# A change to a kernel

A Trainium2 kernel in raw Bass. Each change is traced through the code before it is run; then its result is given, and at the end why.

## The inputs

From the reference program:

~~~python
kernel_name = 'mk_gnn_preln_d2_gnn_r32_e559c8'
~~~

The reference program's inputs, by name, type and shape:

~~~text
x: float32 [512, 1024]
src: int32 [8192]
dst: int32 [8192]
edge_weight: float32 [8192]
L0_gnn_W_hh: float32 [2048, 1024]
L0_gnn_b_hh: float32 [1024]
L0_gnn_W_oo: float32 [2048, 1024]
L0_gnn_b_oo: float32 [1024]
L0_gnn_W_ho: float32 [2048, 1024]
L0_gnn_b_ho: float32 [1024]
L0_gnn_W_a: float32 [1024, 1]
L0_gnn_b_a: float32 [1]
L0_gnn_W_hn: float32 [2048, 1024]
L0_gnn_b_hn: float32 [1024]
L0_gnn_W_on: float32 [2048, 1024]
L0_gnn_b_on: float32 [1024]
L1_gnn_W: float32 [1024, 1024]
L1_gnn_b: float32 [1024]
~~~

## The kernel

This version passes the check below. Parts that the changes do not touch are left out, as marked.

~~~python
from contextlib import ExitStack
import concourse.bass as bass
from concourse import mybir
from concourse.alu_op_type import AluOpType as ALU
ACT = mybir.ActivationFunctionType
AX = mybir.AxisListType
F32, F32R, BF16, F16 = mybir.dt.float32, mybir.dt.float32r, mybir.dt.bfloat16, mybir.dt.float16
F8, U8, I32 = mybir.dt.float8e4, mybir.dt.uint8, mybir.dt.int32
P = 128
EPS = 1e-5
TINY = 1e-30
BIG = float(2 ** 20)
MARK = 64.0
MARK_F8 = 2.0
SPAN = 40
HEAD = 5
TILE_HH, TILE_OO = 2, 12
BLOCK_H = 1
def tile_order(T):
    first = 16
    runs = [(0, first, T - first)]
    runs.append((T - first, TILE_OO, first - TILE_OO))
    runs.append((T - TILE_OO, TILE_HH, TILE_OO - TILE_HH))
    runs.append((T - TILE_HH, 0, TILE_HH))
    return runs
class Step:
    def __init__(self, eng, sem):
        self.eng, self.sem, self.n = eng, sem, 0
    def __call__(self, ins):
        self.n += 1
        ins.then_inc(self.sem, 1)
        self.eng.wait_ge(self.sem, self.n)
def build(nc, x, src, dst, edge_w, W_hh, b_hh, W_oo, b_oo, W_ho, b_ho, W_a, b_a, W_hn, b_hn, W_on, b_on,
          W_1, b_1, out):
    N, D = x.shape
    E = src.shape[0]
    B, K, T = N // P, D // P, E // P
    H = D // 2
    CT = 8
    NC = T // CT
    CE = CT * P
    RUNS = tile_order(T)
    TE = T - TILE_HH
# ... lines 44 to 52 stand in the diff
    def split_no(c):
        return c if c < RAW[0] else c - len(RAW)
# ... lines 55 to 69 stand in the diff
    with ExitStack() as ctx:
        place = [(nc.sbuf_base + 31) // 32 * 32]
        size = {F32: 4, F32R: 4, I32: 4, BF16: 2, F16: 2, U8: 1}
        def sb(name, shape, dt, over=None):
            n = size[dt]
            for d in shape[1:]:
                n *= d
            at = place[0] if over is None else over
            t = nc.alloc_sbuf_tensor_at(name, shape, dt, offset=at)
            if over is None:
                place[0] += (n + 31) // 32 * 32
                assert place[0] <= nc.sbuf_usable_end, (name, place[0])
            return t, at
        def sem(name):
            return ctx.enter_context(nc.semaphore(name))
        banks = ctx.enter_context(nc.psum_tensor("banks", [P, 8 * H], F32))
        bank = [banks[:, i * H:(i + 1) * H] for i in range(8)]
        xf, at = sb("xf", [P, B, D], F32)
        STAGE = 8
        stage, _ = sb("stage", [P, STAGE, H], F32, over=at)
        SLOTS = 4
        w_raw, at = sb("w_raw", [P, SLOTS, D], F32)
# ... lines 92 to 101 stand in the diff
        hf, _ = sb("hf", [P, B, D], F32, over=at + 2 * B * D * 4)
        adjwT, _ = sb("adjwT", [P, B, N], F32, over=at + 3 * B * D * 4)
        ROWS, REPS = 5, 4
        rows, at = sb("rows", [P, ROWS, 2, D], F32)
# ... lines 106 to 117 stand in the diff
        masked, _ = sb("masked", [P, CE], U8)
        lift, at = sb("lift", [P, CE], F32)
        lift_at = at
        tally, _ = sb("tally", [P, E // 2], U8, over=at)
        ids_row, _ = sb("ids_row", [T, 2, P], I32, over=at)
        ids_rowf, _ = sb("ids_rowf", [T, 3, P], F32, over=at + 2 * P * 4)
        me, _ = sb("me", [P, T], F32, over=at + 3 * T * 4)
        rest, _ = sb("rest", [P, T], F32, over=at + CE * 4 - T * 4)
        e_col, _ = sb("e_col", [P, T, 4], BF16)
        dst_q, _ = sb("dst_q", [P, T], F16)
        fold_m, _ = sb("fold_m", [3 * SPAN, SPAN], F32)
        ident, _ = sb("ident", [P, P], F32)
        node_all, _ = sb("node_all", [P, SPANS * SPAN], F16)
        node_no = node_all[:, 0:N]
        zeros, _ = sb("zeros", [P, P], BF16)
        ids_f, _ = sb("ids_f", [P, 3, T], F32)
        ids_i, _ = sb("ids_i", [P, 2, T], I32)
        node_id, _ = sb("node_id", [P, B], F32)
        span_end, _ = sb("span_end", [P, 4 * SPANS], BF16)
        tile_lo, _ = sb("tile_lo", [T, 2], F32)
        tile_row, _ = sb("tile_row", [1, 2 * T], F32, over=lift_at + 6 * P * 4)
        WORDS = -(-SPANS // 2)
        q_row, _ = sb("q_row", [1, T], F32, over=lift_at)
        span_row, _ = sb("span_row", [1, 6, 2 * WORDS], F32, over=lift_at + T * 4)
        in_reach = [sb(f"in_reach{r}", [1, SPANS, T], F16, over=rows_at + (ROWS - 2) * 2 * D * 4 + r * SPANS * T * 2)[0] for r in range(2)]
        pair_word, _ = sb("pair_word", [1, WORDS], I32)
        w_col, _ = sb("w_col", [P, T, 4], BF16)
        part16, _ = sb("part16", [P, T], BF16)
        logit, at = sb("logit", [P, T], F32)
        ex, _ = sb("ex", [P, T], F32, over=at)
        lb, _ = sb("lb", [P, T], F32)
        lifted, _ = sb("lifted", [P, 2, 32], F32)
        liftT, _ = sb("liftT", [P, 2, 32], F32)
        ba_rep, _ = sb("ba_rep", [P, 1], F32)
        ones_f, _ = sb("ones_f", [P, 1], F32)
        nhalf, _ = sb("nhalf", [P, B], F32)
        stats, _ = sb("stats", [P, B, 2, 6], F32)
        mv, _ = sb("mv", [P, B, 2], F32)
        veps, _ = sb("veps", [P, B], F32)
        rstd, _ = sb("rstd", [P, B], F32)
        count, _ = sb("count", [P, B, 2], F32)
        cmax, _ = sb("cmax", [P, B, NC], F32)
        deg_in, _ = sb("deg_in", [P, B], F32)
        deg_out, _ = sb("deg_out", [P, B], F32)
        wsum, _ = sb("wsum", [P, B], F32)
        by_row, _ = sb("by_row", [3 * SPAN, 2, SPANS], F32)
        by_span, _ = sb("by_span", [SPANS, 2, SPAN], F32, over=lift_at + 1024)
        sums, _ = sb("sums", [P, B, 4], F32)
        den, _ = sb("den", [P, B], F32)
        w_out, _ = sb("w_out", [P, B], F32)
        f_dst, _ = sb("f_dst", [P, B], F32)
        f_src, _ = sb("f_src", [P, B], F32)
        rden, _ = sb("rden", [P, B], F32)
        mx, _ = sb("mx", [P, B], F32)
        mrest, _ = sb("mrest", [P, B], F32)
        mpart, _ = sb("mpart", [P, B, 3], BF16)
        table = [[nc.dram_tensor(f"table{k}{s}", [N, D], F32, kind="Internal").ap() for s in range(2)]
                 for k in range(3)]
        h_row = nc.dram_tensor("h_row", [N, D], F32, kind="Internal").ap()
        sum_row = [nc.dram_tensor(f"sum_row{r}", [SPANS, SPAN], F32, kind="Internal").ap() for r in range(2)]
        lift_row = nc.dram_tensor("lift_row", [NC, CT, P], F32, kind="Internal").ap()
        h_out = sem("h_out"); hh_in = [[sem(f"hh_in{side}{r}") for r in range(TILE_HH)] for side in range(2)]; hhT_ready = sem("hhT_ready"); hh_raw_done = sem("hh_raw_done"); fT_raw_done = sem("fT_raw_done"); hh_logits = sem("hh_logits"); h_back = sem("h_back")
# ... lines 180 to 183 left out
        w_in = [sem(f"w_in{s}") for s in range(SLOTS)]
        stored = [sem(f"stored{s}") for s in range(STAGE)]
        row_in = [sem(f"row_in{s}") for s in range(ROWS)]
        hi_done = sem("hi_done"); lo_done = sem("lo_done"); chunk_used = sem("chunk_used")
        bank_done = sem("bank_done"); evac = sem("evac")
# ... lines 189 to 194 left out
        lift_ready = sem("lift_ready"); lift_out = sem("lift_out"); last_out = sem("last_out"); lift_in = sem("lift_in"); lift_full = sem("lift_full"); max_done = sem("max_done")
        head_made = sem("head_made"); tail_made = sem("tail_made"); span_ready = sem("span_ready"); span_full = sem("span_full"); span_out = sem("span_out"); folded = sem("folded"); deg_done = sem("deg_done"); src_made = sem("src_made"); own_act = sem("act_step");
        sums_out = sem("sums_out"); rows_summed = sem("rows_summed"); rows_kept = sem("rows_kept"); rows_out = [sem(f"rows_out{r}") for r in range(2)]; wsum_in = sem("wsum_in"); den_in = sem("den_in"); den_kept = sem("den_kept"); rden_ready = sem("rden_ready"); fdst_ready = sem("fdst_ready"); adjwT_ready = sem("adjwT_ready")
        wsum_ready = sem("wsum_ready"); wdeg_ready = sem("wdeg_ready"); fac_ready = sem("fac_ready")
        mpart_ready = sem("mpart_ready"); me_done = sem("me_done"); arg_ready = sem("arg_ready"); ex_ready = sem("ex_ready")
        adjT_hi_done = sem("adjT_hi_done"); adjT_lo_done = sem("adjT_lo_done")
        hn_hi_done = sem("hn_hi_done"); hn_lo_done = sem("hn_lo_done")
        z_done = sem("z_done"); top_biased = sem("top_biased"); x_again = sem("x_again")
        x2_step = sem("x2_step"); t_ready = sem("t_ready"); out_ready = sem("out_ready")
# ... lines 204 to 210 stand in the diff
                if j in (1, 7):
                    eng.wait_ge(chunk_used, first + (K if j == 1 else 2 * K))
# ... lines 213 to 222 stand in the diff
                eng.wait_ge(bank_done, before + j + 1)
        EDGES_BY = [0] * C_BOT
        for c in range(20, C_BOT):
            if c < 28:
                n = 2 * (c - 19)
            elif c < 32:
                n = 16 + c - 27
            elif c < 36:
                n = 20 + 2 * (c - 31)
            elif c < 44:
                n = 28 + 13 * (c - 35) // 8
            elif c < 52:
                n = 41 + 5 * (c - 43) // 8
            else:
                n = 46 + 16 * (c - 51) // 12
            EDGES_BY[c] = n
        LIFT_AFTER = (24, 28, 33, 38, 43, 53, 59)
# ... lines 240 to 247 stand in the diff
        def send_lift(eng, c):
            eng.wait_ge(lift_ready, c + 1)
            for a in range(0, P, 32):
                eng.dma_start(lift_row[c, :, a:a + 32], liftT[a:a + CT, c % 2, :]).then_inc(
                    lift_out if c < NC - 1 else last_out, 16)
        def fetch_lift(eng, c):
            eng.wait_ge(*((lift_out, 16 * 4 * (c + 1)) if c < NC - 1 else (last_out, 16 * 4)))
            eng.wait_ge(count_done, 2 * B)
            if c >= 1:
                eng.wait_ge(max_done, B * c)
            eng.dma_start(lift[:, :], lift_row[c].rearrange("t p -> (t p)").partition_broadcast(P)).then_inc(lift_in, 16)
        def dst_rep_load(eng, c):
            i0 = c * CT
            for p0, t0, n in RUNS:
                a, z = max(i0, p0), min(i0 + CT, p0 + n)
                if a < z:
                    t = t0 + a - p0
                    eng.dma_start(dst_rep[:, c % REPS, (a - i0) * P:(z - i0) * P],
# ... lines 266 to 268 left out
        def span_code(eng, words, n):
            sp = n % SPANS
            word, low = words[sp // 2], 12 * (sp % 2)
            if n < SPANS:
                code = (word >> low) & 4095
                return eng.snap(code & 63), eng.snap(code >> 6)
            return eng.snap((word >> low) & 63), eng.snap((word >> (low + 6)) & 63)
        def eng_first(eng, first):
# ... lines 277 to 283 left out
        def _(sp):
            for b in range(B):
                sp.dma_start(xf[:, b, :], x[b * P:(b + 1) * P, :]).then_inc(x_in[b], 16)
            def load(c):
                if c - SLOTS in RAW:
                    sp.wait_ge(chunk_used, c - SLOTS + 1)
                elif c >= SLOTS:
                    sp.wait_ge(lo_done, split_no(c - SLOTS) + 1)
                sp.dma_start(w_raw[:, c % SLOTS, :], chunk_rows(c)).then_inc(w_in[c % SLOTS], 16)
            def load_bias(n, vec):
                sp.dma_start(bias[:, n % 2, :], vec.partition_broadcast(P)).then_inc(bias_in[n % 2], 16)
            LEAD = 7
            for c in range(SLOTS):
                load(c)
            sp.dma_start(wa_rep[:, :], W_a.rearrange("d o -> (d o)").partition_broadcast(P)).then_inc(wa_in, 16)
            sp.dma_start(ba_rep[:, :], b_a.partition_broadcast(P)).then_inc(wa_in, 16)
            load_bias(0, b_ho)
            load_bias(1, b_oo)
            sp.wait_ge(h_ready, B)
            sp.dma_start(h_row.rearrange("(b p) d -> p b d", p=P), xf[:, :, :]).then_inc(h_out, 16)
            for c in range(SLOTS, K + LEAD):
                load(c)
            for u in range(UNITS):
                for j in range(8):
                    e = 8 * u + j
                    sp.wait_ge(evac, e + 1)
                    m, n = j // 2, j % 2
                    sp.dma_start(table[u // 2][u % 2][m * P:(m + 1) * P, n * H:(n + 1) * H],
                                 stage[:, e % STAGE, :]).then_inc(stored[e % STAGE], 16)
# ... lines 313 to 322 stand in the diff
                send_lift(sp, c)
                fetch_lift(sp, c)
            load_bias(3, b_on)
            sp.wait_ge(hh_logits, TILE_HH)
            load_bias(4, b_hn)
            sp.wait_ge(me_done, 1)
            sp.dma_start(hf[:, :, :], h_row.rearrange("(b p) d -> p b d", p=P)).then_inc(h_back, 16)
            sp.wait_ge(hn_lo_done, B)
            for c in range(C_BOT + SLOTS, C_BOT + K):
                load(c)
            sp.wait_ge(top_biased, B)
            load_bias(5, b_1)
            for b in range(B):
                sp.dma_start(hf[:, b, :], x[b * P:(b + 1) * P, :]).then_inc(x_again, 16)
            for c in range(C_BOT + K, C_END):
                load(c)
            for j in range(8):
                m, n = j // 2, j % 2
                sp.wait_ge(out_ready, j + 1)
                sp.dma_start(out[m * P:(m + 1) * P, n * H:(n + 1) * H], out_stage[:, j, :]).then_inc(out_stored, 16)
            sp.wait_ge(out_stored, 16 * 8)
        @block.gpsimd
        def _(pool):
            pool.memset(ident[:, :], 0.0).then_inc(consts2, 1)
            pool.iota(node_all[:, :], [[1, SPANS * SPAN]], base=0, channel_multiplier=0,
                      allow_small_or_imprecise_dtypes=True).then_inc(consts, 1)
            pool.iota(node_id[:, :], [[P, B]], base=0, channel_multiplier=1,
# ... lines 350 to 354 left out
            for p in range(3):
                pool.wait_ge(consts2, 2 + p)
                pool.affine_select(out=fold_m[:, :], in_=fold_m[:, :], compare_op=ALU.not_equal, fill=1.0, base=-p * SPAN,
                                   pattern=[[-1, SPAN]], channel_multiplier=1).then_inc(consts2, 1)
# ... lines 359 to 369 left out
            def fetch(i, sides=range(2)):
                kind, slot = kind_of(i), i % ROWS
                if i >= ROWS:
                    pool.wait_ge(edge_done, i - ROWS + 1)
                for side in sides:
                    pool.indirect_dma_start(out=rows[:, slot, side, :], out_offset=None, in_=table[kind][side],
                                            in_offset=bass.IndirectOffsetOnAxis(ap=ids_i[:, side, i:i + 1], axis=0)
                                            ).then_inc(row_in[slot], 16)
# ... lines 378 to 380 left out
            for r in range(REPS, NC):
                pool.wait_ge(member_done, r - REPS + 1)
# ... lines 383 to 390 left out
            for side in range(2):
                for r in range(TILE_HH):
                    i = TE + r
                    pool.indirect_dma_start(out=h_edge[:, side, r, :], out_offset=None, in_=h_row,
                                            in_offset=bass.IndirectOffsetOnAxis(ap=ids_i[:, side, i:i + 1], axis=0)
                                            ).then_inc(hh_in[side][r], 16)
# ... lines 397 to 412 left out
        def _(act):
            def hi(c):
                n = split_no(c)
                act.wait_ge(w_in[c % SLOTS], 16 * (c // SLOTS + 1))
                if n >= 4:
                    act.wait_ge(chunk_used, chunk_of(n - 4) + 1)
                act.activation(w_hi[:, n % 4, :], w_raw[:, c % SLOTS, :], ACT.Copy).then_inc(hi_done, 1)
# ... lines 420 to 433 left out
            act.activation(ids_f[:, :, :], bank[K - 1][:, 0:3 * T].rearrange("p (a t) -> p a t", a=3), ACT.Copy
                           ).then_inc(ids_kept, 1)
            act.activation(tile_row[:, :], bank[K - 1][0:1, 3 * T:5 * T], ACT.Copy).then_inc(ids_kept, 1)
            for f in range(K):
                act.wait_ge(hT_ready, f + 1)
                act.activation(fT_hi[:, f, :], bank[f][:, :], ACT.Copy).then_inc(fT_hi_done, 1)
            hi(2)
            for c in range(REPS):
                dst_rep_load(act, c)
            hi(3)
            def evacuate(u):
                if u == 0:
                    act.wait_ge(h_out, 16)
                for j in range(8):
# ... lines 448 to 451 left out
                    act.activation(stage[:, e % STAGE, :], bank[j][:, :], ACT.Copy).then_inc(evac, 1)
            def count_nodes(half, b):
                act.wait_ge(member_done, (half + 1) * NC // 2)
                if half or b:
                    act.wait_ge(count_done, half * B + b)
                act.activation(tally[:, :], member[:, b, half * (E // 2):(half + 1) * (E // 2)], ACT.Copy,
                               accum_out=count[:, b, half:half + 1]).then_inc(count_done, 1)
# ... lines 459 to 466 stand in the diff
                    act.wait_ge(chunk_used, 2 * K)
                else:
                    act.wait_ge(src_made, n)
# ... lines 470 to 476 stand in the diff
                                   scale=-1.0).then_inc(own_act, 1)
                act.wait_ge(own_act, 2 * n + 2)
                both = pick_src[:, 2 * pair:2 * pair + 2, :]
                act.activation(both, both.bitcast(F16), ACT.Relu, bias=ones_f[:, 0:1], scale=-1.0).then_inc(src_made, 1)
            def keep_span(n):
# ... lines 482 to 484 left out
                act.activation(span_sum[n % 2][0:3 * SPAN, :], bank[4 + n % 2][0:3 * SPAN, :], ACT.Copy,
                               accum_out=by_row[:, n // SPANS, n % SPANS:n % SPANS + 1]).then_inc(span_out, 1)
            def keep_top(banks):
                for j in banks:
                    m, n = j // 2, j % 2
                    bank_ready(act, TOP, j)
                    act.activation(xf[:, m, n * H:(n + 1) * H], bank[j][:, :], ACT.Copy).then_inc(evac, 1)
            def keep_rows(r):
                act.wait_ge(rows_summed, r + 1)
                act.activation(by_span[:, r, :], bank[7][0:SPANS, 4 * P - (r + 1) * SPAN:4 * P - r * SPAN], ACT.Copy).then_inc(rows_kept, 1)
# ... lines 495 to 511 stand in the diff
                    hi(c)
                if c == 3 * K + 3:
                    evacuate(2)
# ... lines 515 to 518 left out
                if FIRST_SRC <= c < FIRST_SRC + EARLY_SRC:
                    pick(c - FIRST_SRC)
                if c in sends:
                    send_lift(act, sends[c])
                if c in fetches:
# ... lines 524 to 544 stand in the diff
                    b = n // 2
                    act.activation(hn_hi[:, b, :], hf[:, b, :], ACT.Copy).then_inc(hn_hi_done, 1)
            act.wait_ge(folded, 2 * SPANS)
            for s in range(B):
                act.activation(adjT_hi[:, s, :], bank[s][:, :], ACT.Copy).then_inc(adjT_hi_done, 1)
            keep_rows(1)
            for c in range(C_BOT, C_BOT + 4):
                hi(c)
            for f in range(K):
                act.wait_ge(z_done, f + 1)
                act.activation(fT_hi[:, f, :], bank[f][:, :], ACT.Copy).then_inc(fT_hi_done, 1)
            for c in range(C_BOT + 4, C_L1):
                hi(c)
            act.wait_ge(adjwT_ready, B)
            for s in range(B):
                act.activation(adjT_hi[:, s, :], adjwT[:, s, :], ACT.Copy).then_inc(adjT_hi_done, 1)
# ... lines 561 to 565 left out
            for f in range(K):
                act.wait_ge(z_done, K + f + 1)
                act.activation(fT_hi[:, f, :], bank[f][:, :], ACT.Copy).then_inc(fT_hi_done, 1)
# ... lines 569 to 571 left out
        def _(dve):
# ... lines 573 to 591 left out
            def lo(c):
                n = split_no(c)
                dve.wait_ge(hi_done, n + 1)
                if n >= 4:
                    dve.wait_ge(chunk_used, chunk_of(n - 4) + 1)
# ... lines 597 to 635 left out
            def span_words():
                reach, other = in_reach
                lo_end, hi_end, first, last, extra, code = (span_row[:, k, 0:SPANS] for k in range(6))
# ... lines 639 to 670 left out
            def lift_chunk(c):
                a, z = c * CT, (c + 1) * CT
                dve.wait_ge(edge_done, min(z, TE))
                if c == NC - 1:
                    dve.wait_ge(hh_logits, TILE_HH)
# ... lines 676 to 688 left out
            def chunk_max(c):
                if c in BY_PE:
                    dve.wait_ge(lift_full, c - 2)
                    b0 = BY_PE[c][1]
                    lifts_of = banks[:, b0 * H:(b0 + 2) * H]
# ... lines 694 to 696 left out
                for b in range(B):
                    if c or b:
                        dve.wait_ge(max_done, B * c + b)
                    dve.tensor_tensor_reduce(masked[:, :], lifts_of, member[:, b, c * CE:(c + 1) * CE], 1.0 / MARK, 0.0,
                                             ALU.mult, ALU.max, cmax[:, b, c:c + 1]).then_inc(max_done, 1)
            def evacuate(u):
                kind = u // 2
                dve.wait_ge(bias_in[kind % 2], 16 * (kind // 2 + 1))
                for j in range(8):
# ... lines 706 to 709 left out
                    dve.tensor_tensor(stage[:, e % STAGE, :], bank[j][:, :], bias[:, kind % 2, n * H:(n + 1) * H],
                                      ALU.add).then_inc(evac, 1)
# ... lines 712 to 714 left out
            step(dve.memset(lifted[:, :, :], 0.0))
            dve.wait_ge(wa_in, 32)
            def whole_features(k):
                dve.wait_ge(chunk_used, K + k + 2)
# ... lines 719 to 725 stand in the diff
                nodes = node_all[:, sp * SPAN:(sp + 1) * SPAN]
                head = pick_dst[slot][:, 0:HEAD, :, :]
                at_head = bass.ds(eng_first(dve, first), HEAD)
                dve.tensor_tensor(head[:, :, 2, :], nodes[:, None, :].broadcast_to([P, HEAD, SPAN]),
                                  dst_q[:, at_head, None].broadcast_to([P, HEAD, SPAN]), ALU.is_equal).then_inc(head_made, 1)
                with dve.Fori(0, extra + 1) as i:
                    q, at_pick = tile_no(dve, first + HEAD + i), tile_no(dve, i + HEAD)
                    dve.tensor_tensor(pick_dst[slot][:, bass.ds(at_pick, 1), 2, :], nodes[:, None, :],
                                      dst_q[:, bass.ds(q, 1), None].broadcast_to([P, 1, SPAN]), ALU.is_equal)
                dve.memset(span_end[:, 2 * n:2 * n + 1], 0.0).then_inc(tail_made, 1)
                dve.wait_ge(head_made, n + 1)
                dve.tensor_tensor(head, head[:, :, 2:3, :].broadcast_to([P, HEAD, 3, SPAN]),
                                  col[:, at_head, 1:4, None].broadcast_to([P, HEAD, 3, SPAN]), ALU.mult)
                dve.wait_ge(tail_made, n + 1)
                with dve.Fori(0, extra + 1) as i:
                    q, at_pick = tile_no(dve, first + HEAD + i), tile_no(dve, i + HEAD)
                    dve.tensor_tensor(pick_dst[slot][:, bass.ds(at_pick, 1), :, :],
                                      pick_dst[slot][:, bass.ds(at_pick, 1), 2:3, :].broadcast_to([P, 1, 3, SPAN]),
                                      col[:, bass.ds(q, 1), 1:4, None].broadcast_to([P, 1, 3, SPAN]), ALU.mult)
                dve.memset(span_end[:, 2 * n + 1:2 * n + 2], 0.0).then_inc(span_ready, 1)
            def hh_edges():
                dve.wait_ge(bias_in[0], 32)
# ... lines 748 to 754 stand in the diff
                                             accum_out=logit[:, TE + r:TE + r + 1]).then_inc(hh_logits, 1)
            lifts = {after: c for c, after in enumerate(LIFT_AFTER)}
            maxes = {after: c for c, after in enumerate(MAX_AFTER)}
            done = 0
            for c in range(4, C_BOT):
                if c not in RAW:
                    lo(c)
# ... lines 762 to 771 stand in the diff
                if c == 8:
                    split3(w_col, ids_f[:, 2, :])
                    for i0, t0, n in RUNS:
                        dve.tensor_copy(dst_q[:, t0:t0 + n], ids_f[:, 1, i0:i0 + n])
                    step(dve.memset(w_col[:, :, 0:1], 1.0))
# ... lines 777 to 793 left out
            def maxima():
                dve.wait_ge(max_done, B * NC)
# ... lines 796 to 803 left out
                        step(dve.tensor_tensor(mrest[:, :], left[:, :], mpart[:, :, k], ALU.subtract))
                        left = mrest
            def exponents():
                dve.wait_ge(me_done, 1)
# ... lines 808 to 814 stand in the diff
                    maxima()
                if n == ME_DVE:
                    exponents()
                if n == PARTS:
# ... lines 819 to 824 left out
            def top_bias(m):
                if m == 0:
                    dve.wait_ge(evac, 8 * UNITS + 8)
# ... lines 828 to 830 left out
            for n in range(SPANS):
                spread(SPANS + n, e_col)
# ... lines 833 to 836 left out
            def out_sums():
                dve.wait_ge(sums_out, 1)
                step(dve.tensor_scalar(deg_out[:, :], sums[:, :, 0], 1.0, None, ALU.max))
                step(dve.tensor_reduce(mrest[:, :], sums[:, :, 1:4], AX.X, ALU.add))
# ... lines 841 to 924 left out
        def _(pe):
            pe.wait_ge(consts, 6)
            for b in range(B):
# ... lines 928 to 935 left out
                for f in range(K - 1):
                    ins = pe.transpose(bank[f][:, b * P:(b + 1) * P], xf[:, b, f * P:(f + 1) * P], ident[:, :])
# ... lines 938 to 940 left out
            for b in range(B):
                ins = pe.transpose(bank[K - 1][:, b * P:(b + 1) * P], xf[:, b, (K - 1) * P:K * P], ident[:, :])
            ins.then_inc(hT_ready, 1)
            def chunk(c, k, slot, banks, evac_wait, first=None):
                pe.wait_ge(lo_done, split_no(c) + 1)
                for j in banks:
                    if first is not None and k == 0:
                        pe.wait_ge(fT_lo_done, first + j + 1)
                    if k == 0 and evac_wait is not None:
                        pe.wait_ge(evac, evac_wait + (j + 1))
                    m, n = j // 2, j % 2
                    for p, (a, b) in enumerate(AB):
                        ins = pe.matmul(bank[j][:, :], fT[a][:, k, m * P:(m + 1) * P],
                                        wS[b][:, slot, n * H:(n + 1) * H],
                                        start=(k == 0 and p == 0), stop=(k == K - 1 and p == 2))
                    if k == K - 1 and j != banks[-1]:
                        ins.then_inc(bank_done, 1)
                ins.then_inc(chunk_used, 1)
            ALL = range(8)
            for k in range(K):
                chunk(k, k, k % 4, ALL, None, first=0)
            for k in range(K):
                chunk(K + k, k, k % 4, ALL, 0)
            def spread_lifts(after):
                for c in BY_PE:
# ... lines 966 to 987 stand in the diff
                                    start=(k == 0), stop=(k == K - 1))
                    if k == K - 1 and j != banks[-1]:
                        ins.then_inc(bank_done, 1)
                ins.then_inc(chunk_used, 1)
            for u in range(2, UNITS):
# ... lines 993 to 1024 stand in the diff
                side, c = k // K, C_HH + k
                pe.wait_ge(hh_raw_done, side * (K // 2) + (k % K) // 2 + 1)
# ... lines 1027 to 1038 stand in the diff
                    pe.matmul(regions, zeros[:, :], node_no[:, 0:4 * B], start=True, stop=True)
                for q in tiles:
                    for s in range(B):
                        pe.matmul(bank[6][:, 4 * s:4 * s + 4], pick_src[:, q, s * P:(s + 1) * P], w_col[:, q, :],
                                  start=False, stop=True, skip_group_check=True)
                if closes:
# ... lines 1045 to 1055 stand in the diff
                                     start=opens, stop=True, skip_group_check=True)
                for j in range(HEAD - 1):
                    product(pick_dst[slot][:, j:j + 1, :, :], first + j, j == 0)
                with pe.Fori(0, extra + 1) as i:
                    product(pick_dst[slot][:, bass.ds(tile_no(pe, i + (HEAD - 1)), 1), :, :], first + (HEAD - 1) + i)
                product(pick_dst[slot][:, bass.ds(tile_no(pe, extra + HEAD), 1), :, :], first + extra + HEAD).then_inc(span_full, 1)
            def fold_span(n):
# ... lines 1063 to 1069 stand in the diff
                    ins = pe.matmul(bank[s][:, sp * SPAN:sp * SPAN + width(sp)],
                                    span_sum[n % 2][0:3 * SPAN, s * P:(s + 1) * P], fold_m[:, 0:width(sp)],
                                    start=True, stop=True)
                ins.then_inc(folded, 1)
                if sp == SPANS - 1:
                    r = n // SPANS
                    if r == 0:
# ... lines 1077 to 1103 stand in the diff
                    pe.wait_ge(adjT_lo_done, n_adj + (s + 1 if i == 0 or n_adj == 0 else B))
                    pe.wait_ge(hn_lo_done, n_hn + i + 1)
                    for f in range(K):
                        if i == 0 and first_layer and f == K - 1:
# ... lines 1108 to 1112 left out
                        for p, (a, b) in enumerate(AB):
                            ins = pe.matmul(bank[f][:, :], hn[a][:, s, f * P:(f + 1) * P], adjT[b][:, s, :],
# ... lines 1115 to 1117 left out
            def products(c0, blocks, first=None):
                banks = range(2 * blocks[0], 2 * blocks[-1] + 2)
                for k in range(K // 2):
                    chunk(c0 + k, k, k % 4, banks, None, first)
                for m in blocks:
                    for k in range(K // 2, K):
                        if m == blocks[0]:
                            pe.wait_ge(lo_done, split_no(c0 + k) + 1)
                        for n in range(2):
                            for p, (a, b) in enumerate(AB):
                                ins = pe.matmul(bank[2 * m + n][:, :], fT[a][:, k, m * P:(m + 1) * P],
                                                wS[b][:, k % 4, n * H:(n + 1) * H],
                                                start=False, stop=(k == K - 1 and p == 2))
                            if k == K - 1 and 2 * m + n != banks[-1]:
                                ins.then_inc(bank_done, 1)
                        if m == blocks[-1]:
                            ins.then_inc(chunk_used, 1)
# ... lines 1135 to 1160 left out
~~~

## The check

Each version is built for the chip and then run in the instruction-level simulator with its race detector on. The run must end, and the outputs must be finite and agree with the reference within bounds. A version can fail by a data race, a semaphore race, a deadlock, NaN or inf, wrong values, a read of memory that it has not written, or a refusal by the build. The simulator fills memory that was never written with NaN and refuses most reads of bytes that still belong to an earlier tile. The race detector takes semaphore waits and drains, with what follows from them, as order. Queue order serves between TensorE's matmuls and transposes, except in the row-tile case below; on another engine it does not order a compute instruction's write after an earlier compute instruction's read, whatever the distance. It also counts as data races, when nothing orders them, two engines on one PSUM bank and 32-partition quadrant, reads included; two matmuls from different row tiles of one tiling mode into one bank and quadrant; and two Pool instructions in which different Q7 cores both read or both write the same 16 partitions, the cores being counted from each operand's start partition. A wait on an engine's compute instruction covers its earlier compute instructions. Most reads of SBUF or PSUM bytes last written under another tensor's name are refused, padding included.

## Change 1, to the kernel above

~~~diff
--- before.py
+++ after.py
@@ -44,9 +44,9 @@
     kind_of = lambda i: 0 if i < T - TILE_OO else 1
     kinds = [(W_ho, b_ho), (W_oo, b_oo)]
     UNITS = 2 * len(kinds)
-    C_TOP = K * UNITS
-    C_HH = C_TOP + 2 * K
-    C_BOT = C_HH + 2 * K
+    C_HH = K * UNITS
+    C_TOP = C_HH + 2 * K
+    C_BOT = C_TOP + 2 * K
     C_L1 = C_BOT + 2 * K
     C_END = C_L1 + K
     RAW = range(2 * K, C_BOT)
@@ -55,15 +55,15 @@
     def chunk_of(n):
         return n if n < RAW[0] else n + len(RAW)
     def chunk_rows(c):
-        if c < C_TOP:
+        if c < C_HH:
             u, k = c // K, c % K
             w, row = kinds[u // 2][0], (u % 2) * D + k * P
-        elif C_HH <= c < C_BOT:
+        elif c < C_TOP:
             w, row = W_hh, (c - C_HH) * P
         elif c < C_L1:
             bottom = c >= C_BOT
             q, k = (c - (C_BOT if bottom else C_TOP)) // K, c % K
-            w, row = (W_hn if bool(q) != bottom else W_on), bottom * D + k * P
+            w, row = (W_on if q else W_hn), bottom * D + k * P
         else:
             w, row = W_1, (c - C_L1) * P
         return w[row:row + P, :]
@@ -92,10 +92,11 @@
         out_stage, _ = sb("out_stage", [P, 8, H], F32, over=at)
         fT_hi, fT_at = sb("fT_hi", [P, K, N], F32R)
         fT_raw, _ = sb("fT_raw", [P, K, N], F32, over=fT_at)
+        h_edge, early_at = sb("h_edge", [P, 2, TILE_HH, D], F32)
         fT_lo, _ = sb("fT_lo", [P, K, N], F32R)
         w_hi, at = sb("w_hi", [P, 4, D], F32R)
         w_lo, _ = sb("w_lo", [P, 4, D], F32R)
-        pick_src, _ = sb("pick_src", [P, T, N], BF16, over=fT_at)
+        pick_src, _ = sb("pick_src", [P, T, N], BF16, over=early_at)
         member, at = sb("member", [P, B, E], U8)
         hn_hi, _ = sb("hn_hi", [P, B, D], F32R, over=at)
         hn_lo, _ = sb("hn_lo", [P, B, D], F32R, over=at + B * D * 4)
@@ -106,12 +107,11 @@
         rows_at = at
         adjT_hi, _ = sb("adjT_hi", [P, B, N], F32R, over=at + ROWS * 2 * D * 4 - 2 * B * N * 4)
         adjT_lo, _ = sb("adjT_lo", [P, B, N], F32R, over=at + ROWS * 2 * D * 4 - B * N * 4)
-        h_edge, at = sb("h_edge", [P, 2, TILE_HH, D], F32)
-        dst_rep, _ = sb("dst_rep", [P, REPS, CE], I32, over=at)
+        dst_rep, _ = sb("dst_rep", [P, REPS, CE], I32, over=early_at)
         SPANS = -(-N // SPAN)
         width = lambda sp: min(SPAN, N - sp * SPAN)
         tail = rows_at + ROWS * 2 * D * 4 - 2 * B * N * 4
-        pick_dst = [sb(f"pick_dst{r}", [P, T, 3, SPAN], BF16, over=base)[0] for r, base in enumerate((tail, at))]
+        pick_dst = [sb(f"pick_dst{r}", [P, T, 3, SPAN], BF16, over=base)[0] for r, base in enumerate((tail, fT_at))]
         wa_rep, at = sb("wa_rep", [P, D], F32)
         span_sum = [sb(f"span_sum{r}", [P, N], F32, over=at + r * N * 4)[0] for r in range(2)]
         bias, at = sb("bias", [P, 2, D], F32)
@@ -204,7 +204,8 @@
         out_stored = sem("out_stored")
         TOP, HH, BOT, L1 = UNITS, UNITS + 1, UNITS + 2, UNITS + 3
         first_chunk = {TOP: C_TOP, HH: C_HH, BOT: C_BOT, L1: C_L1}
-        done_before = {TOP: 7 * UNITS, HH: 7 * UNITS + 6, BOT: 7 * UNITS + 9, L1: 7 * UNITS + 15}
+        LAST_TOP = (4, 5, 6, 7, 2, 3)
+        done_before = {HH: 7 * UNITS, TOP: 7 * UNITS + 3, BOT: 7 * UNITS + 9, L1: 7 * UNITS + 15}
         def bank_ready(eng, unit, j):
             first, before = first_chunk.get(unit, K * unit), done_before.get(unit, 7 * unit)
             if unit == BOT:
@@ -213,10 +214,10 @@
                 else:
                     eng.wait_ge(bank_done, before + max(j, 1))
             elif unit == TOP:
-                if j in (1, 7):
-                    eng.wait_ge(chunk_used, first + (2 * K if j == 1 else K))
+                if j in (1, LAST_TOP[-1]):
+                    eng.wait_ge(chunk_used, first + (K if j == 1 else 2 * K))
                 else:
-                    eng.wait_ge(bank_done, before + (j - 1 if j > 1 else 6))
+                    eng.wait_ge(bank_done, before + (2 + LAST_TOP.index(j) if j else 1))
             elif j == (3 if unit == HH else 7):
                 eng.wait_ge(chunk_used, first + (2 * K if unit == HH else K))
             else:
@@ -240,8 +241,10 @@
         SEND_AFTER = (25, 29, 34)
         FETCH_AFTER = (26, 30, 35)
         MAX_AFTER = (27, 32, 37, 41, 50, 57, 62)
-        BY_PE = {3: (C_TOP + 4, 0), 4: (C_TOP + K + 4, 6), 5: (C_HH + 4, 6), 6: (C_HH + 13, 4)}
-        LAST_MAX, ME_PE, ME_DVE, PARTS, EXP = 4, 4, 6, 8, 4
+        BY_PE = {3: (C_HH + 3, 2), 4: (C_HH + 10, 2), 5: (C_TOP + K, 0), 6: (C_TOP + K + 4, 0)}
+        HH_BANK = 4
+        LAST_MAX, ME_PE, ME_DVE, PARTS, EXP = 5, range(6, 10), 10, 12, 10
+        DEG_PE = (*range(1, 5), *range(10, 22))
         FIRST_SRC, EARLY_SRC = 17, 3 * T // 8
         SRC_PAIRS = [*range(T // 4, T // 2), *range(T // 8, T // 4), *range(T // 8)]
         SP_LIFT = 7
@@ -313,10 +316,8 @@
                 if u == 1:
                     load_bias(2, b_hh)
                 for c in range(K * (u + 1) + (SLOTS if u else LEAD), K * (u + 2) + SLOTS):
-                    if c < C_TOP + SLOTS:
+                    if c < C_HH + SLOTS:
                         load(c)
-            for c in range(C_TOP + SLOTS, C_HH + SLOTS):
-                load(c)
             for c in range(C_HH + SLOTS, C_BOT + SLOTS):
                 load(c)
             for c in range(SP_LIFT, NC):
@@ -459,8 +460,8 @@
             def keep_edges(side):
                 for g in range(K // 2):
                     act.wait_ge(hhT_ready, side * (K // 2) + g + 1)
-                    act.activation(fT_raw[:, 2 * g:2 * g + 2, side * 2 * P:(side + 1) * 2 * P],
-                                   bank[4 + g % 2].rearrange("p (f e) -> p f e", f=2), ACT.Copy).then_inc(hh_raw_done, 1)
+                    act.activation(h_edge[:, side, :, 2 * g * P:2 * (g + 1) * P],
+                                   bank[g % 2 if side else g].rearrange("p (f e) -> p f e", f=2), ACT.Copy).then_inc(hh_raw_done, 1)
             def pick(n):
                 pair = SRC_PAIRS[n]
                 if n == 0:
@@ -470,7 +471,7 @@
                 if pair == T // 8:
                     act.wait_ge(fT_raw_done, K // 2)
                 if pair < T // 8:
-                    act.wait_ge(chunk_used, C_HH + K + pair + 1)
+                    act.wait_ge(hh_logits, TILE_HH)
                 for r in range(2):
                     i = tile_at(2 * pair + r)
                     act.activation(pick_src[:, 2 * pair + r, :].bitcast(F16), node_no, ACT.Abs, bias=ids_f[:, 0, i:i + 1],
@@ -495,17 +496,14 @@
             sends = {after: c for c, after in enumerate(SEND_AFTER)}
             fetches = {after: c for c, after in enumerate(FETCH_AFTER)}
             for c in range(4, C_BOT):
-                if c == C_TOP + 10:
+                if c == 39:
+                    keep_edges(0)
+                if c == 42:
+                    keep_edges(1)
+                if c == 46:
                     for s in range(STAGE):
                         act.wait_ge(stored[s], 16 * UNITS)
-                    keep_top(range(2, 8))
-                if c == C_TOP + 14:
                     keep_top(range(2))
-                if c == C_HH + 4:
-                    act.wait_ge(chunk_used, C_HH)
-                    keep_edges(0)
-                if c == C_HH + 8:
-                    keep_edges(1)
                 if c == K + 3:
                     evacuate(0)
                 if c not in RAW:
@@ -524,21 +522,22 @@
                     fetch_lift(act, fetches[c])
             for pair in range(EARLY_SRC, T // 2):
                 pick(pair)
-            act.wait_ge(hh_logits, TILE_HH)
+            keep_top(LAST_TOP)
             act.wait_ge(edge_done, TE)
             for n in range(SPANS):
                 keep_span(n)
                 if n == EXP:
                     act.wait_ge(arg_ready, 1)
                     act.activation(ex[:, :], me[:, :], ACT.Exp, scale=-1.0).then_inc(ex_ready, 1)
-                    act.wait_ge(deg_done, 1)
-                    act.activation(sums[:, :, :], bank[6][:, 0:4 * B].rearrange("p (b k) -> p b k", k=4), ACT.Copy).then_inc(sums_out, 1)
             act.wait_ge(folded, SPANS)
             for s in range(B):
                 act.activation(adjwT[:, s, :], bank[s][:, :], ACT.Copy).then_inc(adjwT_ready, 1)
             keep_rows(0)
             for n in range(SPANS):
                 keep_span(SPANS + n)
+                if SPANS + n == DEG_PE[-1] + 1:
+                    act.wait_ge(deg_done, 1)
+                    act.activation(sums[:, :, :], bank[6][:, 0:4 * B].rearrange("p (b k) -> p b k", k=4), ACT.Copy).then_inc(sums_out, 1)
                 if n % 2 == 1 and n < 2 * B:
                     if n == 1:
                         act.wait_ge(h_back, 16)
@@ -719,7 +718,9 @@
                 dve.tensor_tensor(fT_raw[:, k:k + 2, :], fT_hi[:, k:k + 2, :].bitcast(F32),
                                   fT_lo[:, k:k + 2, :].bitcast(F32), ALU.add).then_inc(fT_raw_done, 1)
             def spread(n, col):
-                sp, slot = n % SPANS, (n + 1) % 2
+                sp, slot = n % SPANS, n % 2
+                if n == 1:
+                    dve.wait_ge(chunk_used, C_BOT)
                 if n >= 2:
                     dve.wait_ge(span_full, n - 1)
                 first, extra = span_code(dve, words, n)
@@ -748,7 +749,7 @@
                 for r in range(TILE_HH):
                     for n in range(2):
                         bank_ready(dve, HH, 2 * r + n)
-                        ins = dve.tensor_tensor(h_edge[:, 0, r, n * H:(n + 1) * H], bank[2 * r + n][:, :],
+                        ins = dve.tensor_tensor(h_edge[:, 0, r, n * H:(n + 1) * H], bank[HH_BANK + 2 * r + n][:, :],
                                                 bias[:, 0, n * H:(n + 1) * H], ALU.add)
                     step(ins)
                     dve.scalar_tensor_tensor(h_edge[:, 0, r, :], h_edge[:, 0, r, :], 0.0, wa_rep[:, :], ALU.max, ALU.mult,
@@ -762,10 +763,8 @@
                 if c - 4 < NC:
                     for b in range(B):
                         build_member(c - 4, b)
-                if c == C_BOT - 1:
+                if c == 51:
                     hh_edges()
-                    dve.wait_ge(hh_logits, TILE_HH)
-                    spread(0, w_col)
                 for i in range(done, EDGES_BY[c]):
                     edge(i)
                 done = max(done, EDGES_BY[c])
@@ -808,7 +807,7 @@
                 step(dve.tensor_reduce(me[:, :], bank[7][:, 0:3 * T].rearrange("p (t k) -> p t k", k=3), AX.X, ALU.add))
                 step(dve.tensor_scalar(rest[:, :], me[:, :], 1.0 / MARK_F8, -BIG, ALU.mult, ALU.add))
                 dve.tensor_tensor(me[:, :], rest[:, :], lb[:, :], ALU.subtract).then_inc(arg_ready, 1)
-            for n in range(1, SPANS):
+            for n in range(SPANS):
                 spread(n, w_col)
                 if n == LAST_MAX:
                     chunk_max(NC - 1)
@@ -966,22 +965,20 @@
                     if BY_PE[c][0] == after:
                         pe.wait_ge(lift_ready, c + 1)
                         if c == 3:
-                            pe.wait_ge(evac, 8 * UNITS - 8 + 2)
-                        elif c == 4:
-                            pe.wait_ge(evac, 8 * UNITS + 6)
+                            pe.wait_ge(hh_raw_done, K // 2)
                         elif c == 5:
-                            pe.wait_ge(max_done, B * 5)
+                            pe.wait_ge(evac, 8 * UNITS + 2)
                         else:
-                            pe.wait_ge(hh_raw_done, K)
+                            pe.wait_ge(max_done, B * c)
                         b0 = BY_PE[c][1]
                         for t in range(CT):
                             ins = pe.matmul(bank[b0 + t // 4][:, t % 4 * P:(t % 4 + 1) * P],
                                             lifted[:, c % 2, t:t + 1].broadcast_to([P, P]), ident[:, :], start=True, stop=True)
                         ins.then_inc(lift_full, 1)
-            def raw_chunk(c, k, banks, evac_wait=8 * UNITS - 8):
+            def raw_chunk(c, k, banks, evac_wait):
                 pe.wait_ge(w_in[c % SLOTS], 16 * (c // SLOTS + 1))
                 for j in banks:
-                    if k == 0:
+                    if k == 0 and evac_wait is not None:
                         pe.wait_ge(evac, evac_wait + j + 1)
                     m, n = j // 2, j % 2
                     ins = pe.matmul(bank[j][:, :], fT_raw[:, k, m * P:(m + 1) * P], w_raw[:, c % SLOTS, n * H:(n + 1) * H],
@@ -993,32 +990,23 @@
                 for k in range(K):
                     pe.wait_ge(fT_raw_done, k // 2 + 1)
                     raw_chunk(u * K + k, k, ALL, u * 8 - 8)
-            for k in range(K):
-                raw_chunk(C_TOP + k, k, range(2, 8))
-                spread_lifts(C_TOP + k)
-            pe.wait_ge(max_done, B * 4)
-            for k in range(K):
-                raw_chunk(C_TOP + K + k, k, range(2))
-                spread_lifts(C_TOP + K + k)
             def transpose_edges(side):
                 for r in range(TILE_HH):
                     pe.wait_ge(hh_in[side][r], 16)
                 for g in range(K // 2):
-                    step_no = side * (K // 2) + g
-                    if step_no < 2:
-                        pe.wait_ge(evac, 8 * UNITS + g + 3)
+                    if side == 0:
+                        pe.wait_ge(evac, 8 * UNITS - 8 + g + 1)
                     else:
-                        pe.wait_ge(hh_raw_done, step_no - 1)
+                        pe.wait_ge(hh_raw_done, g + 1 if g < 2 else K // 2 + g - 1)
                     for i in range(2):
                         for r in range(TILE_HH):
                             f = 2 * g + i
-                            ins = pe.transpose(bank[4 + g % 2][:, (2 * i + r) * P:(2 * i + r + 1) * P],
+                            ins = pe.transpose(bank[g % 2 if side else g][:, (2 * i + r) * P:(2 * i + r + 1) * P],
                                                h_edge[:, side, r, f * P:(f + 1) * P], ident[:, :])
                     ins.then_inc(hhT_ready, 1)
+            transpose_edges(0)
             pe.wait_ge(words_ready, 1)
             words = [pe.value_load(pair_word[0:1, q:q + 1], min_val=0, max_val=4096 ** 2 - 1) for q in range(WORDS)]
-            transpose_edges(0)
-            pe.wait_ge(evac, 8 * UNITS + 8)
             for k in range(2 * K):
                 if k == K - 2:
                     transpose_edges(1)
@@ -1027,12 +1015,22 @@
                 pe.wait_ge(w_in[c % SLOTS], 16 * (c // SLOTS + 1))
                 for j in range(2 * TILE_HH):
                     r, n = j // 2, j % 2
-                    ins = pe.matmul(bank[j][:, :], fT_raw[:, k % K, (2 * side + r) * P:(2 * side + r + 1) * P],
+                    if k == 0:
+                        pe.wait_ge(evac, 8 * UNITS - 8 + HH_BANK + j + 1)
+                    ins = pe.matmul(bank[HH_BANK + j][:, :],
+                                    h_edge[:, side, k % 2, (k % K // 2 * 2 + r) * P:(k % K // 2 * 2 + r + 1) * P],
                                     w_raw[:, c % SLOTS, n * H:(n + 1) * H], start=(k == 0), stop=(k == 2 * K - 1))
                     if k == 2 * K - 1 and j < 2 * TILE_HH - 1:
                         ins.then_inc(bank_done, 1)
                 ins.then_inc(chunk_used, 1)
                 spread_lifts(c)
+            for k in range(K):
+                raw_chunk(C_TOP + k, k, range(2), None)
+            pe.wait_ge(hh_logits, TILE_HH)
+            pe.wait_ge(max_done, B * 5)
+            for k in range(K):
+                raw_chunk(C_TOP + K + k, k, LAST_TOP, None)
+                spread_lifts(C_TOP + K + k)
             def degrees(tiles, opens=False, closes=False):
                 regions = bank[6][:, 0:4 * B]
                 if opens:
@@ -1045,11 +1043,13 @@
                     pe.matmul(regions, zeros[:, :], node_no[:, 0:4 * B], start=False, stop=True,
                               skip_group_check=True).then_inc(deg_done, 1)
             def add_span(n):
-                sp, slot, rows3 = n % SPANS, (n + 1) % 2, slice(0, 3 * SPAN)
+                sp, slot, rows3 = n % SPANS, n % 2, slice(0, 3 * SPAN)
                 out_bank = bank[4 + n % 2]
                 first, extra = span_code(pe, words, n)
                 if n >= 2:
                     pe.wait_ge(span_out, n - 1)
+                if n < 2:
+                    pe.wait_ge(evac, 8 * UNITS + 3 + n)
                 pe.wait_ge(span_ready, n + 1)
                 def product(picks, q, opens=False):
                     return pe.matmul(out_bank[rows3, :], picks, pick_src[:, bass.ds(tile_no(pe, q), 1), :],
@@ -1063,7 +1063,8 @@
                 sp = n % SPANS
                 pe.wait_ge(span_out, n + 1)
                 if n == 0:
-                    pe.wait_ge(hh_logits, TILE_HH)
+                    pe.wait_ge(evac, 8 * UNITS + 8)
+                    pe.wait_ge(max_done, B * 7)
                 if n == SPANS:
                     pe.wait_ge(adjwT_ready, B)
                 for s in range(B):
@@ -1077,27 +1078,24 @@
                         pe.wait_ge(arg_ready, 1)
                     pe.matmul(bank[7][0:SPANS, 4 * P - (r + 1) * SPAN:4 * P - r * SPAN], by_row[:, r, :], fold_m[:, :],
                               start=True, stop=True).then_inc(rows_summed, 1)
-            def node_maxima():
+            def node_maxima(part):
                 pe.wait_ge(mpart_ready, 1)
-                for t in range(T):
+                for t in range(part * T // len(ME_PE), (part + 1) * T // len(ME_PE)):
                     for b in range(B):
                         ins = pe.matmul(bank[7][:, 3 * t:3 * t + 3], member[:, b, t * P:(t + 1) * P].bitcast(F8),
                                         mpart[:, b, :], start=(b == 0), stop=(b == B - 1))
-                ins.then_inc(me_done, 1)
-            pe.wait_ge(hh_raw_done, K)
-            pe.wait_ge(src_made, EARLY_SRC)
-            pe.wait_ge(max_done, B * 6)
-            degrees(range(T // 4, T), opens=True)
-            pe.wait_ge(max_done, B * 7)
+                if t == T - 1:
+                    ins.then_inc(me_done, 1)
             pe.wait_ge(src_made, T // 2)
             for n in range(2 * SPANS):
                 add_span(n)
                 if n:
                     fold_span(n - 1)
-                if n == ME_PE:
-                    degrees(range(T // 4), closes=True)
-                if n == ME_PE:
-                    node_maxima()
+                if n in DEG_PE:
+                    part = DEG_PE.index(n)
+                    degrees(range(4 * part, 4 * part + 4), part == 0, part == len(DEG_PE) - 1)
+                if n in ME_PE:
+                    node_maxima(ME_PE.index(n))
             fold_span(2 * SPANS - 1)
             def features(order, n_adj, n_hn, first_layer):
                 for i, s in enumerate(order):
~~~

### Trace

1. The hunks in order:
- Constants: HH chunks now precede TOP chunks. NC = 8 follows from seven `LIFT_AFTER` entries plus a last one, so T = 64. With D = 1024, K = 8, B = 4, SPANS = 13 and UNITS = 4: C_HH = 32, C_TOP = 48, C_BOT = 64.
- `chunk_rows`: weight row selection.
- SBUF: `h_edge` moves between `fT_raw` and `fT_lo`; `pick_src` and `dst_rep` go to `early_at`, `pick_dst1` to `fT_at`.
- `LAST_TOP`, `done_before`, `bank_ready`.
- `BY_PE`, `HH_BANK`, `LAST_MAX`, `ME_PE`, `DEG_PE`.
- SP load loops.
- ACT: `keep_edges` into `h_edge`, the `pick` wait, `keep_top` places, the `sums` copy.
- DVE: `spread` slot and wait, HH banks, `hh_edges` at c = 51, spread loop from 0.
- PE: lift waits, edge transposes, HH, TOP, `degrees` and `node_maxima` in parts.

2. Weights. New TOP q = 0 uses W_hn for banks 0,1 (m = 0), and q = 1 uses W_on for the rest. Before, `bool(q) != bottom` gave W_on first, for banks 2..7, then W_hn for 0,1. Bottom still has q = 0 W_hn, q = 1 W_on. The values agree. SP loads: u = 2 ends at 35, u = 3 loads none, then 36..67. Each waits `chunk_used, c - SLOTS + 1`, and PE issues 32..63 in that order.

3. Overlays. `h_edge`, `fT_lo`, `w_hi`, `w_lo` are 16 KiB each, 64 KiB together, exactly `pick_src` (64·512·2). `pick_dst1` is 64·3·40·2 = 15360 bytes within 16 KiB of `fT_raw`. The allocated total does not change. Pairs 16..31 lie over `w_hi`/`w_lo` and wait `chunk_used, 2 * K`; pairs 8..15 over `fT_lo` wait `fT_raw_done, K // 2`; pairs 0..7 over `h_edge` wait `hh_logits, TILE_HH`. The first 24 picks are pairs 16..31 and 8..15, so the `h_edge` pairs come only after the ACT loop. `dst_rep` shared `h_edge`'s bytes before, so the gather still faces the same overlay.

4. In-place edge transpose: does `keep_edges` clobber what PE still reads? Step g transposes columns 2gP..2gP+256 of both r, and ACT rewrites just those after `hhT_ready`. Bank column block 2i+r goes to `h_edge[side, i, (2g+r)P]`. The HH matmul reads `k % 2` and `(k % K // 2 * 2 + r) * P`, so i = k%2, g = (k%K)//2. For k = 11: i = 1, g = 1, columns 256+128r. Matches, behind `hh_raw_done` 6. At k = 15 the wait is 8.

5. Banks for the transposes. Side 0 uses banks 0..3 behind evac 25..28, unit 3's copies. Side 1, g = 0,1 wait hh_raw_done 1,2; g = 2,3 wait 5,6, the side-1 readers of banks 0,1. HH uses banks 4..7 behind evac 29..32. TOP's first half in banks 0,1 follows HH's hh_raw_done 8. Closed.

6. Counts. bank_done is 28 after four units, 31 after HH, 32 after TOP bank 0. For LAST_TOP, bank 4 is 33, 5 is 34, 6 is 35, 7 is 36, 2 is 37. `before + (2 + index)` with before = 31 gives 33..37; bank 0 gives 32. Bank 1 waits chunk_used 56 and bank 3 waits 64. BOT's base is 37. `hh_edges` waits 29, 30, 31, then chunk_used 48. While DVE writes side 0 of `h_edge`, only side-1 matmuls remain.

7. Lifts. c = 3 in banks 2,3 after chunk 35 waits hh_raw_done 4; c = 4 after chunk 42 waits max_done 16, the reader of those banks. c = 5 in banks 0,1 after chunk 56 waits evac 34, both copied; c = 6 after chunk 60 waits 24. TOP's second half reuses banks 2..7 behind `hh_logits` and max_done 20. All overwrites have their reader's wait.

8. Deadlock? DVE max 3 (c = 41) needs lift 3, which needs lift_ready 4 (DVE c = 38) and `keep_edges(0)` (ACT c = 39, after `fetch_lift(2)` needing max_done 8 from DVE c = 32). Max 4 (c = 50) needs chunk 42, which needs `keep_edges(1)`; ACT reaches that after picks needing early work only. `hh_edges` at 51 needs HH complete, now possible. Max 5 (c = 57) needs chunk 56: hh_logits, max_done 20, and evac 34 from ACT c = 46. Max 6 (c = 62) needs lift_ready 7 (c = 59). No cycle.

9. `words_ready` now stands before HH. Its producer's call is left out, but `in_reach` lies in rows slots 3 and 4, which edges 3 and 4 refill by DVE c = 22. The pool gather's preceding lines are left out too; the printed part puts it after the member waits.

10. `spread(0)` now writes slot 0, the rows tail (slots 3,4). Their last edge reads are 58 and 59, inside the first 60 edges, so by c = 62. Is the write ordered after those DVE reads? `chunk_max(6)`, at c = 62, waits `max_done, B * c + b` on DVE's own instructions, covering earlier ones. Its position relative to that trip's edges is left out; `lift_chunk(7)`, which waits edge_done 62, must also run before SP can send lift 7. Nothing printed exposes a gap. `spread(1)` writes over `fT_raw` behind `chunk_used, C_BOT`; its last PE reader is chunk 63. Later spreads wait `span_full`.

11. `wa_rep` under `span_sum`: ACT lost its direct hh_logits wait, but `pick(24)` waits it earlier and edge_done TE remains. `keep_top` writes `xf` over `stage` after `stored` reaches 64 for every slot.

12. Span phase. `add_span(0)` and `(1)` wait evac 35 and 36, banks 4 and 5 in LAST_TOP order. `fold_span(0)` waits evac 40 and max_done 28, freeing banks 0..3, 6 and 7. It runs in trip n = 1 before the first `degrees`, which opens bank 6. DEG_PE has 4 + 12 = 16 entries, four tiles each, 64; nothing else starts a group in bank 6 meanwhile. The ACT copy comes after keep_span(22), and trip 21 closes the group. `out_sums` is defined only after the DVE spread loop, so it cannot hold up spreads needed by trip 21.

13. Maxima: chunk_max(7) and `maxima` after spread(5); PE parts at trips 6..9, 16 tiles each, me_done at t = 63. `exponents` after spread(10), which needs only span_full 9. ACT waits arg_ready after keep_span(10), which needs spread(10) already issued. PE add_span(12) needs span_out 11, given before that exponent copy's wait. The bank 7 row sum waits arg_ready, so DVE has read it. `hf` loads after me_done, and `hn_hi` over `member` after h_back. No cycle or overwrite.

14. End: `fT_hi` overwrites `pick_dst1` after z_done, behind all PE product reads. `adjT_hi` overwrites slot 0 after folded 26. ACT's bank 6 read precedes its adjT_hi increments.

15. No fault was met. The riskiest new access is `pick_dst1` over `fT_raw`, closed by `dve.wait_ge(chunk_used, C_BOT)`; next is the in-place `h_edge`, closed by `hhT_ready` and `hh_raw_done`. Residual doubt lies in the unprinted gather and lift lines. The forecast is a pass.

Verdict before the run: it passes the check (chance of passing: 80 in 100).

### Result

The version passed the check. It also gave the right result on a Trainium2 chip.

## Why change 1 passed

A near version read memory that it had not written, or went out of bounds:

~~~text
RuntimeError: Attempt to read data for sbuf tensor pick_dst1_70 (id: 27) accessed memory that's potentially conflicting with
  - fT_raw_54 (line 78, 
~~~

From that version to this one:

~~~diff
--- before.py
+++ after.py
@@ -1044,5 +1044,5 @@
                               skip_group_check=True).then_inc(deg_done, 1)
             def add_span(n):
-                sp, slot, rows3 = n % SPANS, (n + 1) % 2, slice(0, 3 * SPAN)
+                sp, slot, rows3 = n % SPANS, n % 2, slice(0, 3 * SPAN)
                 out_bank = bank[4 + n % 2]
                 first, extra = span_code(pe, words, n)
~~~

PE must read the `pick_dst` buffer that DVE filled for the same span. DVE's `spread` now has `sp, slot = n % SPANS, n % 2`, and `add_span` has `sp, slot, rows3 = n % SPANS, n % 2, slice(0, 3 * SPAN)`. Span 0 is therefore written and read in `pick_dst0`, and span 1 in `pick_dst1`, which lies over `fT_raw`. PE waits `span_ready, n + 1` first. A refill of the same slot waits `span_full, n - 1`, so `add_span(n - 2)` has finished with it.

The near version kept `(n + 1) % 2` in `add_span` alone. At n = 0 the wait for `span_ready` 1 covers `pick_dst0`, yet PE reads `pick_dst1`, whose bytes were last written as `fT_raw`. The message names exactly that pair. The count was met; the address was wrong. The rule comes from the check: "Most reads of SBUF or PSUM bytes last written under another tensor's name are refused".

The kernel before the change used `(n + 1) % 2` on both engines, and that agreement protected it. The reversal puts span 0 in the rows tail, while `spread(1)` takes `fT_at` only after `dve.wait_ge(chunk_used, C_BOT)`, when the last `fT_raw` matmul is done. The chip's result with the mismatched slot is not run.

The trace in hindsight. The forecast was right, but the trace never compared the two slot expressions. Steps 10 and 12 followed `spread` and `add_span` apart, and step 15 calls the `pick_dst1` overlay "closed by" the `chunk_used` wait. That wait protects the write; PE's matching `n % 2` protects the read.

Step 9, "`in_reach` lies in rows slots 3 and 4", is false: two buffers of 13·64·2 = 1664 bytes make 3328, inside slot 3's 8192 bytes. Edge 3 is reached at c = 21, since `EDGES_BY[21]` is 4.

Step 13, `spread(10)` "needs only span_full 9", omits DVE's own `head_made` 11 and `tail_made` 11.

Steps 9 and 10 leaned on left-out lines. The pass settles their doubts about the gather, `words_ready` and edge order for this check.

To carry over. When a change flips the slot parity of a double buffer, compare the slot expression on the writing and the reading engine for the first spans; a satisfied semaphore count says nothing about which buffer was filled.
